# A change to a kernel

A Trainium2 kernel in raw Bass. Each change is traced through the code before it is run; then its result is given, and at the end why.

## The inputs

From the reference program:

~~~python
kernel_name = 'mk_xattn_ffn_d1_seqx_r4_ac5f2b'
~~~

The reference program's inputs, by name, type and shape:

~~~text
x: float32 [128, 128, 256]
ctx_1024: float32 [128, 128, 256]
L0_xattn_Wq: float32 [256, 256]
L0_xattn_bq: float32 [256]
L0_xattn_Wkv: float32 [256, 512]
L0_xattn_bkv: float32 [512]
L0_xattn_Wo: float32 [256, 256]
L0_xattn_bo: float32 [256]
L0_ffn_w_router: float32 [256]
L0_ffn_w_block: float32 [256, 256]
~~~

## The kernel

This version passes the check below. Parts that the changes do not touch are left out, as marked.

~~~python
import math
from contextlib import ExitStack
import concourse.bass as bass
from concourse import mybir
def cross_attention_routed_ffn(
    nc: bass.Bass,
    x: bass.AP,
    ctx_in: bass.AP,
    w_q: bass.AP,
    b_q: bass.AP,
    w_kv: bass.AP,
    b_kv: bass.AP,
    w_o: bass.AP,
    b_o: bass.AP,
    w_router: bass.AP,
    w_block: bass.AP,
    out: bass.AP,
):
    f32 = mybir.dt.float32
    f32r = mybir.dt.float32r
    ALU = mybir.AluOpType
    ACT = mybir.ActivationFunctionType
    AX = mybir.AxisListType
    B, T, E = x.shape
    H = 16
    D = E // H
    P = 128
    C = E // P
    J = 4
    KEEP = int(T * 0.75)
    DROP = T - KEEP
    EPS = 1e-5
    LOWEST = -3.4028234663852886e38
    SCALE = 1.0 / D ** 0.5
    assert T == P and E == C * P and B % 16 == 0 and DROP % 8 == 0
    GROUP = 8
    R = 16
    RX = 18
    LEAD = 8
    FIRST_QUAD = 8
    CUBIC = 0.044715
    SLOPE = (2.0 / math.pi) ** 0.5
    ZW = E + 2
    ctx = ExitStack()
    with ctx:
        def sb(name, shape, dt=f32):
            return ctx.enter_context(nc.sbuf_tensor(name, shape, dt))
        def sem(name):
            return ctx.enter_context(nc.semaphore(name))
# ... lines 50 to 57 left out
        v_sb = sb("v_sb", [P, 2, E])
# ... lines 59 to 110 left out
        ps_s = ctx.enter_context(nc.psum_tensor("ps_s", [P, J + 1, C, 2, T], f32))
        ps_t = ctx.enter_context(nc.psum_tensor("ps_t", [P, 512], f32))
        ps_a = ctx.enter_context(nc.psum_tensor("ps_a", [P, 512], f32))
        ps_q = ctx.enter_context(nc.psum_tensor("ps_q", [P, 512], f32))
# ... lines 115 to 119 left out
        def bank(b, j):
            return J if j == 0 and b % 2 == 1 else j
        def inputs_bank(b):
            return ps_a if b in (1, 3) else ps_t
        def keys_bank(b):
            return ps_fifth if b == 0 else ps_q
        def stripes(b):
            return (b // 4 - FIRST_QUAD // 4) // 2 * 256 + 256
        def has(b):
            return 0 <= b < B
        def upto(b):
            return min(b + 1, B)
        def pair(b):
            return b % R // 2
        def landed(b):
            return b // R * 16 + 16
        def pair_x(b):
            return b % RX // 2
        def landed_x(b):
            return b // RX * 16 + 16
        x_in = [sem(f"x_in{i}") for i in range(RX // 2)]
        c_in = [sem(f"c_in{i}") for i in range(8)]
        stored = [sem(f"stored{i}") for i in range(8)]
        w_in = {n: sem(f"w_{n}_in") for n in "qkvoz"}
        qk_bias_in, vo_bias_in = sem("qk_bias_in"), sem("vo_bias_in")
        const_ready = sem("const_ready")
# ... lines 146 to 170 left out
        recip_ready, recip_23_ready = sem("recip_ready"), sem("recip_23_ready")
        v_mm = sem("v_mm")
        v_ready = sem("v_ready")
        v_pad_ready = sem("v_pad_ready")
        a_mm = sem("a_mm")
        o_ready = sem("o_ready")
        o_mm = sem("o_mm")
        x1_ready = sem("x1_ready")
        xt_mm = sem("xt_mm")
        xt_hi_ready = sem("xt_hi_ready")
        xt_ready = sem("xt_ready")
        z_mm = sem("z_mm")
        z_ready = sem("z_ready")
        square_ready = sem("square_ready")
        factor_ready = sem("factor_ready")
        cubic_ready = sem("cubic_ready")
        tanh_ready = sem("tanh_ready")
        gelu_ready, gelu_sum_ready = sem("gelu_ready"), sem("gelu_sum_ready")
        score_mm = sem("score_mm")
        cand_ready = sem("cand_ready")
        top_found = sem("top_found")
        top_dropped = sem("top_dropped")
        keep_row_ready = sem("keep_row_ready")
        keep_mm = sem("keep_mm")
        keep_col_ready = sem("keep_col_ready")
        beta_ready = sem("beta_ready")
        u_ready, u_act_ready = sem("u_ready"), sem("u_act_ready")
        square_act_ready, gelu_dve_ready = sem("square_act_ready"), sem("gelu_dve_ready")
        final_ready = sem("final_ready")
        block = ctx.enter_context(nc.Block())
        U_ON_ACT = tuple(range(B - 13, B - 8)) + tuple(range(B - 5, B))
        SQUARE_ON_ACT, GELU_ON_DVE = B - 5, B - 7
        def u_on_act(b):
            return sum(1 for n in U_ON_ACT if n <= b)
        @block.sync
        def _(sp):
            def load_x(b):
                if b % 2 == 0 and has(b):
                    if has(b - RX):
                        sp.wait_ge(x1_ready, upto(b + 1 - RX))
                    sp.dma_start(x_sb[:, b % RX:b % RX + 2, :],
                                 x[b:b + 2, :, :].rearrange("b t e -> t b e")).then_inc(x_in[pair_x(b)], 16)
            def load_c(b):
                if b % 2 == 0 and has(b):
                    if has(b - 8):
                        sp.wait_ge(t_mm, upto(b - 7))
                    sp.dma_start(c_sb[:, b % 8:b % 8 + 2, :],
                                 ctx_in[b:b + 2, :, :].rearrange("b t e -> t b e")).then_inc(c_in[pair(b)], 16)
            def store(b):
                if b % 2 == 0 and has(b):
                    sp.wait_ge(final_ready, upto(b + 1))
                    sp.dma_start(out[b:b + 2, :, :].rearrange("b t e -> t b e"),
                                 z_sb[:, b % R:b % R + 2, 0:E]).then_inc(stored[pair(b)], 16)
            def queries_even_odd_of_pair(b):
                if b == 2:
                    sp.wait_ge(q_eo_zero, 1)
                if b == 4:
                    sp.wait_ge(q_eo_zero, 2)
                sp.wait_ge(q_raw_ready, b + 2)
                n, h = (b // 4) % 2, b % 4
                for par in range(2):
                    for j in range(J):
                        rows = slice(32 * j + D * par, 32 * j + D * par + D)
                        sp.dma_start(q_eo[rows, n, par, :, h:h + 2, :],
                                     q_raw[rows, :, h * T:(h + 2) * T]).then_inc(q_eo_pair_in[b], 16)
            def queries_even_odd(b, m):
                if has(b) and b >= FIRST_QUAD:
                    n = (b // 4) % 2
                    sp.wait_ge(q_raw_ready, b + 2 + 2 * m)
                    if m == 0:
                        sp.wait_ge(s_mm[J - 1], b - 4)
                    for par in range(2):
                        for j in range(J):
                            rows = slice(32 * j + D * par, 32 * j + D * par + D)
                            sp.dma_start(q_eo[rows, n, par, m, :, :], q_raw[rows, m, :]).then_inc(q_eo_in[n], 16)
            load_x(0)
            load_c(0)
            load_x(2)
            load_c(2)
            load_x(4)
            load_c(4)
            load_x(6)
            sp.dma_start(w_z_sb[:, :, 0:E], w_block.rearrange("(c p) e -> p c e", p=P)).then_inc(w_in["z"], 16)
            with nc.allow_non_contiguous_dma(reason="a vector of 256 elements, once"):
                sp.dma_start(w_z_sb[:, :, E:E + 1], w_router.rearrange("(c p a) -> p c a", p=P, a=1)).then_inc(w_in["z"], 16)
            sp.dma_start(bv_sb[:, :], b_kv[E:2 * E].rearrange("(a e) -> a e", a=1).to_broadcast([P, E])).then_inc(vo_bias_in, 16)
            sp.dma_start(bo_sb[:, :], b_o.rearrange("(a e) -> a e", a=1).to_broadcast([P, E])).then_inc(vo_bias_in, 16)
            load_x(8)
            sp.dma_start(w_o_sb[:, :, :], w_o.rearrange("(c p) e -> p c e", p=P)).then_inc(w_in["o"], 16)
            load_c(6)
            load_x(10)
            load_x(12)
            queries_even_odd_of_pair(2)
            load_c(8)
            load_x(14)
            load_c(10)
            queries_even_odd_of_pair(4)
            load_c(12)
            load_x(16)
            load_c(14)
            queries_even_odd_of_pair(6)
            for s in range(3, B + 18):
                if s % 4 == 0:
                    queries_even_odd(s + 4, 0)
                elif s % 4 == 1:
                    queries_even_odd(s + 3, 1)
                if s >= 4:
                    load_c(s + 12)
                store(s - 17)
                load_x(s + 15)
            for n in range(8):
                sp.wait_ge(stored[n], B)
        @block.tensor
        def _(pe):
            pe.wait_ge(const_ready, 1)
            def turn_identity(times):
                for n in range(times):
                    nc.tensor.transpose(ps_s[:, 0, 0, n % 2, :], ident[:, :], ident[:, :])
            turn_identity(24)
            def three_terms(dst, lhs, rhs):
                terms = [(a, b) for a, b in ((0, 0), (1, 0), (0, 1))]
                for c in range(C):
                    for n, (a, b) in enumerate(terms):
                        last = nc.tensor.matmul(dst, lhs(a, c), rhs(b, c), start=(c == 0 and n == 0),
                                                stop=(c == C - 1 and n == len(terms) - 1))
                return last
            def full_terms(dst, lhs, rhs):
                for c in range(C):
                    last = nc.tensor.matmul(dst, lhs(c), rhs(c), start=(c == 0), stop=(c == C - 1))
                return last
            def mean_of_block_weights():
                pe.wait_ge(w_in["z"], 32)
                pe.wait_ge(t_lo_ready, upto(3))
                full_terms(ps_mean, lambda c: minus_mean[:, :], lambda c: w_z_sb[:, c, :]).then_inc(w_mean_mm, 1)
            def queries_and_keys_ready(b):
                if b >= FIRST_QUAD:
                    if b % 4 == 0 and has(b):
                        pe.wait_ge(q_eo_in[(b // 4) % 2], stripes(b))
                elif b % 2 == 0:
                    if b == 0:
                        pe.wait_ge(q_raw_ready, upto(b + 1))
                    else:
                        pe.wait_ge(q_eo_pair_in[b], 128)
                    pe.wait_ge(k_ready, upto(b + 1))
            def inputs_ready(b):
                if has(b):
                    pe.wait_ge(xhat_ready, upto(b))
                    if b % 2 == 0:
                        pe.wait_ge(c_in[pair(b)], landed(b))
            def scores(b):
                if not has(b):
                    return
                r2, h = (b // 4) % 2, b % 4
                if b == 0:
                    queries_and_keys_ready(b)
                if has(b - 1):
                    pe.wait_ge(recip_23_ready, upto(b - 1))
                    pe.wait_ge(exp_ready[1], upto(b - 1))
                for c in range(C):
                    for j in range(J):
                        rows = slice(32 * j, 32 * j + 32)
                        mm = nc.tensor.matmul(ps_s[:, bank(b, j), c, :, :], k_sb[rows, r2, c, h * T:(h + 1) * T],
                                              q_eo[rows, r2, :, c, h, :], start=True, stop=True)
                        if c == C - 1:
                            mm.then_inc(s_mm[j], 1)
            def router_bank_free(b):
                if b % GROUP == 5 and has(b - 13):
                    pe.wait_ge(cand_ready, upto(b - 13 + 7))
                if b % GROUP == 1 and has(b - 17):
                    pe.wait_ge(keep_col_ready, upto(b - 17 + 7))
            def transpose_inputs(b, settled=False):
                if not has(b):
                    return
                if not settled:
                    inputs_ready(b)
                if has(b - LEAD - 4):
                    pe.wait_ge(z_ready, upto(b - LEAD - 4))
                elif 2 <= b <= 4:
                    pe.wait_ge(t_lo_ready, upto(b - 2))
                elif b > 4:
                    pe.wait_ge(t_lo_ready, upto(b - 1))
                for kind in range(2):
                    for c in range(C):
                        src = (xhat[:, b % 4, c * P:(c + 1) * P] if kind == 0
                               else c_sb[:, b % 8, c * P:(c + 1) * P])
                        n = kind * C + c
                        mm = nc.tensor.transpose(inputs_bank(b)[:, n * T:(n + 1) * T], src, ident[:, :])
                mm.then_inc(t_mm, 1)
            def transpose_x1(b, settled=False):
                if not has(b):
                    return
                if not settled:
                    pe.wait_ge(x1_ready, upto(b))
                slot = b + 3
                quad = slot // 4 * 4 + 4
                if has(quad):
                    pe.wait_ge((q_raw_ready, k_ready)[slot % 4 // 2], quad + 2 + slot % 2 * 2)
                else:
                    pe.wait_ge(xt_ready, upto(b - 1))
                for c in range(C):
                    mm = nc.tensor.transpose(ps_xt[:, c * T:(c + 1) * T], x1_sb[:, b % R, c * P:(c + 1) * P], ident[:, :])
                mm.then_inc(xt_mm, 1)
            def scaled_values_ready(b):
                pe.wait_ge(v_pad_ready, upto(b))
            def attention(b, settled=False):
                if not has(b):
                    return
                if not settled:
                    scaled_values_ready(b)
                if b == B - 2:
                    pe.wait_ge(v_ready, upto(b + 1))
                elif has(b - 1):
                    pe.wait_ge(x1_ready, upto(b - 1))
                for c in range(C):
                    for par in range(2):
                        for j in range(J):
                            mm = nc.tensor.matmul(ps_attn[32 * j:32 * j + 32, c * T:(c + 1) * T],
                                                  v_pad[:, b % 2, c * J + j, par:par + 2, :].rearrange("p a d -> p (a d)"),
                                                  e_sb[:, b % 3, j, c, par, :],
                                                  start=(par == 0), stop=(par == 1))
                mm.then_inc(a_mm, 1)
# ... lines 392 to 414 left out
                    pe.wait_ge(w_z_lo_ready, 1)
                three_terms(ps_z,
                            lambda a, c: (xt_hi, xt_lo)[a][:, b % 2, c * T:(c + 1) * T],
                            lambda a, c: (w_z_hi, w_z_lo)[a][:, c, :]).then_inc(z_mm, 1)
            def queries_or_keys_of_pair(b, kind):
                w = "qk"[kind]
                pe.wait_ge(t_lo_ready, upto(b + 1))
                if kind == 0 and b > 0:
                    pe.wait_ge(k_ready, upto(b - 1))
                elif b > 0:
                    pe.wait_ge(q_raw_ready, upto(b + 1))
                if b == 0:
                    pe.wait_ge(w_lo_ready[w], 1)
                n, h = (b // 4) % 3, b % 4
                for m in range(C):
                    mm = three_terms((ps_q, keys_bank(b))[kind][:, m * 2 * T:(m + 1) * 2 * T],
                                     lambda a, c: (w_hi, w_lo)[a][w][:, c, m * P:(m + 1) * P],
                                     lambda a, c: (t_hi, t_lo)[a][:, n, kind, c, h * T:(h + 2) * T])
                mm.then_inc((q_mm, k_mm)[kind], 2)
            def queries_or_keys(s):
                b, kind, m = s // 4 * 4 + 4, s % 4 // 2, s % 2
                if not has(b):
                    return
                w = "qk"[kind]
                pe.wait_ge(xt_ready, upto(s - 4))
                if kind == 0 and m == 0:
                    pe.wait_ge(t_lo_ready, upto(b + 3))
                mm = three_terms(ps_q[:, :],
                                 lambda a, c: (w_hi, w_lo)[a][w][:, c, m * P:(m + 1) * P],
                                 lambda a, c: (t_hi, t_lo)[a][:, (b // 4) % 3, kind, c, :])
                mm.then_inc((q_mm, k_mm)[kind], 2)
            def projection(b, settled=False):
                if not has(b):
                    return
                if not settled:
                    pe.wait_ge(o_ready, upto(b))
                pe.wait_ge(v_ready, upto(b + 1))
                if b == 0:
                    pe.wait_ge(w_in["o"], 16)
                full_terms(ps_proj,
                           lambda c: o_sb[:, b % 2, c * T:(c + 1) * T],
                           lambda c: w_o_sb[:, c, :]).then_inc(o_mm, 1)
            def candidates(b):
                if b % GROUP == 0 and has(b):
                    pe.wait_ge(z_ready, upto(b + 7))
                    pe.wait_ge(exp_ready[0], upto(b + 11))
                    r = b % R
                    nc.tensor.transpose(ps_cand, z_sb[:, r:r + GROUP, E], ident[:, :]).then_inc(score_mm, 8)
            def keep_columns(b):
                if b % GROUP == 0 and has(b):
                    pe.wait_ge(keep_row_ready, upto(b + 7))
                    pe.wait_ge(exp_ready[0], upto(b + 15))
                    nc.tensor.transpose(ps_keep, keep_row[:, :], ident[:, :]).then_inc(keep_mm, 8)
            transpose_inputs(0)
            transpose_inputs(1)
            turn_identity(6)
            transpose_inputs(2)
            queries_or_keys_of_pair(0, 0)
            queries_or_keys_of_pair(0, 1)
            transpose_inputs(3)
            scores(0)
            queries_or_keys_of_pair(2, 0)
            transpose_inputs(4)
            queries_or_keys_of_pair(2, 1)
            scores(1)
            mean_of_block_weights()
            transpose_inputs(5)
            values(0)
            transpose_inputs(6)
            queries_or_keys_of_pair(4, 0)
            transpose_inputs(7)
            queries_and_keys_ready(2)
            attention(0)
            for s in range(2, B - 1):
                sure = 20 <= s < B - 8
                scores(s)
                if s < 4:
                    transpose_inputs(2 * s + 4)
                values(s - 1)
                block_product(s - 4, sure)
                if s < 4:
                    queries_or_keys_of_pair(2 * s, 1)
                else:
                    queries_or_keys(s)
                keep_columns(s - 16)
                candidates(s - 12)
                projection(s - 2, sure)
                queries_and_keys_ready(s + 1)
                if s >= 4:
                    inputs_ready(s + LEAD)
                if sure:
                    scaled_values_ready(s - 1)
                transpose_x1(s - 3, sure)
                transpose_inputs(s + LEAD if s >= 4 else 2 * s + 5, s >= 4)
                router_bank_free(s + 1)
                attention(s - 1, sure)
                if s == 2:
                    queries_or_keys_of_pair(6, 0)
            scores(B - 1)
            values(B - 2)
            block_product(B - 5)
            projection(B - 3)
            transpose_x1(B - 4)
            values(B - 1)
            attention(B - 2)
            keep_columns(B - 16)
            transpose_x1(B - 3)
            block_product(B - 4)
            projection(B - 2)
            attention(B - 1)
            transpose_x1(B - 2)
            projection(B - 1)
            block_product(B - 3)
            transpose_x1(B - 1)
            block_product(B - 2)
            block_product(B - 1)
            candidates(B - 8)
            keep_columns(B - 8)
        @block.scalar
        def _(act):
            def weights_high(n):
                act.wait_ge(w_in[n], 16)
                nc.scalar.activation(w_hi[n][:, :, :], raw_w[n], ACT.Copy,
                                     scale=SCALE if n == "q" else 1.0).then_inc(w_hi_ready[n], 1)
            def block_weights_high():
                act.wait_ge(w_z_ready, 1)
                nc.scalar.copy(w_z_hi[:, :, :], w_z_sb[:, :, :]).then_inc(w_z_hi_ready, 1)
            def x1_high(b, settled=False):
                if has(b):
                    act.wait_ge(xt_mm, upto(b))
                    nc.scalar.copy(xt_hi[:, b % 2, :], ps_xt).then_inc(xt_hi_ready, 1)
            def exps(b, j, settled=False, halves=range(C)):
                if not has(b):
                    return
                if 0 in halves:
                    act.wait_ge(max_ready[j], upto(b))
                    if j == 3 and has(b - 3) and not settled:
                        act.wait_ge(a_mm, upto(b - 3))
                for c in halves:
                    for par in range(2):
                        h = c * 2 * J + 2 * j + par
                        last = nc.scalar.activation(e_sb[:, b % 3, j, c, par, :], ps_s[:, bank(b, j), c, par, :], ACT.Exp,
                                                    bias=neg_max[:, b % 4, h:h + 1],
                                                    accum_out=(ps_s[:, j, c, par, 0:1] if j >= 2 else
                                                               sums[:, b % 4, c, j, par:par + 1]))
                if C - 1 in halves:
                    last.then_inc(exp_ready[j], 1)
            def inputs_high(b):
                if has(b):
                    act.wait_ge(t_mm, upto(b))
                    n, h = (b // 4) % 3, b % 4
                    nc.scalar.copy(t_hi[:, n, :, :, h * T:(h + 1) * T].rearrange("p k c t -> p (k c) t"),
                                   inputs_bank(b)[:, :].rearrange("p (n t) -> p n t", t=T)).then_inc(t_hi_ready, 1)
            def attention_copy(b, settled=False):
                if has(b):
                    act.wait_ge(a_mm, upto(b))
                    if has(b - 2) and not settled:
                        act.wait_ge(o_mm, upto(b - 2))
                    nc.scalar.copy(o_sb[:, b % 2, :], ps_attn).then_inc(o_ready, 1)
            def gelu_square(b):
                act.wait_ge(z_ready, upto(b))
                if b - 4 < GELU_ON_DVE:
                    act.wait_ge(gelu_ready, upto(b - 4))
                else:
                    act.wait_ge(gelu_dve_ready, b - 4 - GELU_ON_DVE + 1)
                nc.scalar.activation(g_sb[:, b % 4, :], z_sb[:, b % R, 0:E], ACT.Square).then_inc(square_act_ready, 1)
            def unprocessed(b):
                g, k, r = (b // GROUP) % 2, b % GROUP, b % R
                act.wait_ge(beta_ready, upto(b))
                act.wait_ge(xt_mm, upto(b))
                nc.scalar.activation(x1_sb[:, r, :], x1_sb[:, r, :], ACT.Identity, bias=beta[:, g, k:k + 1],
                                     scale=alpha[:, g, k:k + 1]).then_inc(u_act_ready, 1)
            def gelu_tanh(b):
                if has(b):
                    act.wait_ge(cubic_ready, upto(b))
                    nc.scalar.activation(g_sb[:, b % 4, :], g_sb[:, b % 4, :], ACT.Tanh, scale=SLOPE).then_inc(tanh_ready, 1)
            def first_queries_even_odd():
                act.wait_ge(q_mm, upto(1))
                act.wait_ge(bq_even_odd_ready, 2)
                for c in range(C):
                    for par in range(2):
                        last = nc.scalar.activation(q_eo[:, 0, par, c, 0:2, :].rearrange("p h t -> p (h t)"),
                                                    ps_q[:, c * 2 * T:(c + 1) * 2 * T], ACT.Identity,
                                                    bias=bq_even_odd[:, par, c:c + 1], scale=head_mask[:, par:par + 1])
                last.then_inc(q_raw_ready, 2)
            act.dma_start(raw_w["q"], w_q.rearrange("(c p) e -> p c e", p=P)).then_inc(w_in["q"], 16)
            act.dma_start(raw_w["k"], w_kv[:, 0:E].rearrange("(c p) e -> p c e", p=P)).then_inc(w_in["k"], 16)
            with nc.allow_non_contiguous_dma(reason="vectors of 256 elements, once"):
                act.dma_start(bq_sb[:, :], b_q.rearrange("(c p) -> p c", p=P)).then_inc(qk_bias_in, 16)
                act.dma_start(bk_sb[:, :], b_kv[0:E].rearrange("(c p) -> p c", p=P)).then_inc(qk_bias_in, 16)
            act.dma_start(raw_w["v"], w_kv[:, E:2 * E].rearrange("(c p) e -> p c e", p=P)).then_inc(w_in["v"], 16)
            weights_high("q")
            weights_high("k")
# ... lines 608 to 624 left out
            for s in range(2, B):
                sure = 20 <= s < B - 1
                x1_high(s - 4, sure)
                if s == 3:
                    inputs_high(9)
                elif s >= 4:
                    inputs_high(s + LEAD - 1)
                attention_copy(s - 2, sure)
                exps(s - 1, 0)
                gelu_tanh(s - 7)
                if s < 4:
                    inputs_high(2 * s + 4)
                exps(s, 3, sure)
                exps(s, 2)
                exps(s, 1)
# ... lines 640 to 668 left out
        def _(dve):
            def even_odd_mask():
                dve.wait_ge(const_ready, 1)
                nc.vector.tensor_reduce(head_mask[:, :], ident[:, :].rearrange("p (g q d) -> p q g d", q=2, d=D), AX.XY,
                                        ALU.add).then_inc(head_mask_ready, 1)
            def query_bias():
                dve.wait_ge(qk_bias_in, 32)
                nc.vector.tensor_scalar(bq_sb[:, :], bq_sb[:, :], SCALE, None, ALU.mult).then_inc(bq_scaled, 1)
                dve.wait_ge(bq_scaled, 1)
                dve.wait_ge(head_mask_ready, 1)
                for par in range(2):
                    nc.vector.tensor_scalar(bq_even_odd[:, par, :], bq_sb[:, :], head_mask[:, par:par + 1], None,
                                            ALU.mult).then_inc(bq_even_odd_ready, 1)
            def weights_low(n):
                dve.wait_ge(w_hi_ready[n], 1)
                nc.vector.scalar_tensor_tensor(w_lo[n][:, :, :], raw_w[n], SCALE if n == "q" else 1.0,
                                               w_hi[n][:, :, :].bitcast(f32), ALU.mult,
                                               ALU.subtract).then_inc(w_lo_ready[n], 1)
            def centre_block_weights():
                dve.wait_ge(w_mean_mm, 1)
                for c in range(C):
                    last = nc.vector.tensor_tensor(w_z_sb[:, c, :], w_z_sb[:, c, :], ps_mean, ALU.add)
                last.then_inc(w_z_ready, 1)
            def maxima(b, j):
                if not has(b):
                    return
                dve.wait_ge(s_mm[j], upto(b))
                nc.vector.tensor_reduce(neg_max[:, b % 4, :].rearrange("p (c j q) -> p j c q", c=C, j=J)[:, j, :, :],
                                        ps_s[:, bank(b, j), :, :, :], AX.X, ALU.max, negate=True).then_inc(max_ready[j], 1)
            def block_weights_low():
                dve.wait_ge(w_z_hi_ready, 1)
                nc.vector.tensor_tensor(w_z_lo[:, :, :], w_z_sb[:, :, :], w_z_hi[:, :, :].bitcast(f32),
                                        ALU.subtract).then_inc(w_z_lo_ready, 1)
            def x1_low(b):
                if has(b):
                    dve.wait_ge(xt_hi_ready, upto(b))
                    nc.vector.tensor_tensor(xt_lo[:, b % 2, :], ps_xt, xt_hi[:, b % 2, :].bitcast(f32),
                                            ALU.subtract).then_inc(xt_ready, 1)
            def residual(b, settled=False):
                if has(b):
                    dve.wait_ge(o_mm, upto(b))
                    if not settled:
                        dve.wait_ge(xb_ready, upto(b))
                    nc.vector.tensor_tensor(x1_sb[:, b % R, :], ps_proj, x_sb[:, b % RX, :],
                                            ALU.add).then_inc(x1_ready, 1)
            def stats2_of_pair(b):
                if b % 2 == 0 and has(b):
                    dve.wait_ge(x1_ready, upto(b + 1))
                    nc.vector.bn_stats(st2[:, pair(b), :],
                                       x1_sb[:, b % R:b % R + 2, :].rearrange("p q e -> p e q")).then_inc(st2_ready, 2)
            def stats2_of_one(b):
                dve.wait_ge(x1_ready, upto(b))
                nc.vector.bn_stats(st2_one[:, b % 2, :], x1_sb[:, b % R, :]).then_inc(st2_one_ready, 1)
            def aggregate2_of_one(b):
                dve.wait_ge(st2_one_ready, b - (B - 2) + 1)
                nc.vector.bn_aggr(mean_var_one[:, b % R, :], st2_one[:, b % 2, :]).then_inc(mean_var_one_ready, 1)
            def stats1_of_pair(b):
                if b % 2 == 0 and has(b):
                    dve.wait_ge(x_in[pair_x(b)], landed_x(b))
                    nc.vector.bn_stats(st1[:, pair(b), :],
                                       x_sb[:, b % RX:b % RX + 2, :].rearrange("p q e -> p e q")).then_inc(st1_ready, 2)
            def inverse_sums_23(b):
                if has(b):
                    dve.wait_ge(exp_ready[2], upto(b))
                    nc.vector.reciprocal(recip[:, b % 4, :].rearrange("p (c j q) -> p j c q", c=C, j=J)[:, 2:4, :, :],
                                         ps_s[:, 2:4, :, :, 0]).then_inc(recip_23_ready, 1)
            def inverse_sums_01(b):
                if has(b):
                    dve.wait_ge(exp_ready[0], upto(b))
                    nc.vector.reciprocal(recip[:, b % 4, :].rearrange("p (c j q) -> p c j q", c=C, j=J)[:, :, 0:2, :],
                                         sums[:, b % 4, :, :, :]).then_inc(recip_ready, 1)
            def inputs_low(b):
                if has(b):
                    n, h = (b // 4) % 3, b % 4
                    dve.wait_ge(t_hi_ready, upto(b))
                    part = (slice(None), n, slice(None), slice(None), slice(h * T, (h + 1) * T))
                    nc.vector.tensor_tensor(t_lo[part].rearrange("p k c t -> p (k c) t"),
                                            inputs_bank(b)[:, :].rearrange("p (n t) -> p n t", t=T),
                                            t_hi[part].rearrange("p k c t -> p (k c) t").bitcast(f32),
                                            ALU.subtract).then_inc(t_lo_ready, 1)
            def queries_of_pair(b):
                dve.wait_ge(q_mm, b + 2)
                if b == 2:
                    dve.wait_ge(bq_scaled, 1)
                if b == 6:
                    dve.wait_ge(q_eo_pair_in[2], 128)
                h = b % 4
                nc.vector.tensor_tensor(q_raw[:, :, h * T:(h + 2) * T], ps_q[:, :].rearrange("p (c t) -> p c t", c=C),
                                        bq_sb[:, :].rearrange("p (c a) -> p c a", a=1).to_broadcast([P, C, 2 * T]),
                                        ALU.add).then_inc(q_raw_ready, 2)
            def keys_of_pair(b):
                dve.wait_ge(k_mm, b + 2)
                if b == 0:
                    dve.wait_ge(qk_bias_in, 32)
                n, h = (b // 4) % 2, b % 4
                nc.vector.tensor_tensor(k_sb[:, n, :, h * T:(h + 2) * T],
                                        keys_bank(b)[:, :].rearrange("p (c t) -> p c t", c=C),
                                        bk_sb[:, :].rearrange("p (c a) -> p c a", a=1).to_broadcast([P, C, 2 * T]),
                                        ALU.add).then_inc(k_ready, 2)
            def queries(b, m):
                if has(b):
                    dve.wait_ge(q_mm, b + 2 + 2 * m)
                    if b == FIRST_QUAD:
                        dve.wait_ge(q_eo_pair_in[4], 128)
                        dve.wait_ge(q_eo_pair_in[6], 128)
                    else:
                        dve.wait_ge(q_eo_in[(b // 4 - 1) % 2], stripes(b - 4))
                    nc.vector.tensor_scalar(q_raw[:, m, :], ps_q[:, :], bq_sb[:, m:m + 1], None,
                                            ALU.add).then_inc(q_raw_ready, 2)
            def keys(b, m):
                if has(b):
                    dve.wait_ge(k_mm, b + 2 + 2 * m)
                    dve.wait_ge(s_mm[J - 1], b - 4)
                    nc.vector.tensor_scalar(k_sb[:, (b // 4) % 2, m, :], ps_q[:, :], bk_sb[:, m:m + 1], None,
                                            ALU.add).then_inc(k_ready, 2)
            def values_and_bias(b, settled=False):
                if has(b):
                    dve.wait_ge(v_mm, upto(b))
                    if b == 0:
                        dve.wait_ge(vo_bias_in, 32)
                    if has(b - 2) and not settled:
                        dve.wait_ge(v_pad_ready, upto(b - 2))
                    nc.vector.tensor_tensor(v_sb[:, b % 2, :], ps_v, bv_sb[:, :], ALU.add).then_inc(v_ready, 1)
            def product_scaled(b):
                if has(b):
                    dve.wait_ge(z_mm, upto(b))
                    dve.wait_ge(rstd2_ready, upto(b))
                    if b % 2 == 0 and has(b - R):
                        dve.wait_ge(stored[pair(b)], landed(b - R))
                    if b == 0:
                        dve.wait_ge(w_lo_ready["v"], 1)
                    nc.vector.tensor_scalar(z_sb[:, b % R, :], ps_z, rstd2[:, b % R:b % R + 1], None,
                                            ALU.mult).then_inc(z_ready, 1)
            def gelu_product(b):
                dve.wait_ge(tanh_ready, upto(b))
                nc.vector.scalar_tensor_tensor(z_sb[:, b % R, 0:E], g_sb[:, b % 4, :], 1.0, z_sb[:, b % R, 0:E],
                                               ALU.add, ALU.mult).then_inc(gelu_dve_ready, 1)
            def router(b, step):
                if b % GROUP or not has(b):
                    return
                if step == 0:
                    dve.wait_ge(score_mm, upto(b + 7))
                    nc.vector.tensor_scalar(cand[:, :], ps_cand[:, ::-1], -1.0, None, ALU.mult).then_inc(cand_ready, 8)
                elif step <= 8:
                    rnd, replace = divmod(step - 1, 2)
                    if replace:
                        dve.wait_ge(top_found, b + 2 * rnd + 2)
                        nc.vector.match_replace(cand[:, :], top8[:, :], cand[:, :], LOWEST).then_inc(top_dropped, 2)
                    else:
                        if rnd == 0:
                            dve.wait_ge(cand_ready, b + 8)
                        else:
                            dve.wait_ge(top_dropped, b + 2 * rnd)
                        nc.vector.max(top8[:, :], cand[:, :]).then_inc(top_found, 2)
                elif step == 9:
                    dve.wait_ge(top_dropped, b + 8)
                    if has(b - 1):
                        dve.wait_ge(keep_mm, b)
                    nc.vector.tensor_scalar(keep_row[0:GROUP, ::-1], cand[:, :], LOWEST, None, ALU.is_gt).then_inc(keep_row_ready, 8)
                elif step == 10:
                    dve.wait_ge(keep_mm, b + 8)
                    dve.wait_ge(rstd2_ready, b + 8)
                    g, r = (b // GROUP) % 2, b % R
                    nc.vector.scalar_tensor_tensor(drop_rstd[:, g, :], ps_keep[:, 0:GROUP], -1.0, rstd2[:, r:r + GROUP], ALU.add, ALU.mult)
                    nc.vector.tensor_scalar(half_keep[:, g, :], ps_keep[:, 0:GROUP], 0.5, None, ALU.mult).then_inc(keep_col_ready, 8)
            def final(b, settled=False):
                if has(b):
                    if b in U_ON_ACT:
                        dve.wait_ge(u_act_ready, u_on_act(b))
                    else:
                        dve.wait_ge(u_ready, b + 1 - u_on_act(b))
                    if settled:
                        pass
                    elif b < GELU_ON_DVE:
                        dve.wait_ge(gelu_ready, upto(b))
                    else:
                        dve.wait_ge(gelu_dve_ready, b - GELU_ON_DVE + 1)
                    k, r = b % GROUP, b % R
                    nc.vector.scalar_tensor_tensor(z_sb[:, r, 0:E], z_sb[:, r, 0:E], half_keep[:, (b // GROUP) % 2, k:k + 1],
                                                   x1_sb[:, r, :], ALU.mult, ALU.add).then_inc(final_ready, 1)
            even_odd_mask()
            stats1_of_pair(0)
            weights_low("q")
            stats1_of_pair(2)
            weights_low("k")
            inputs_low(0)
            inputs_low(1)
            query_bias()
            stats1_of_pair(4)
            inputs_low(2)
            nc.vector.memset(v_pad[:, :, :, :, :], 0.0).then_inc(v_pad_zero, 1)
            keys_of_pair(0)
            inputs_low(3)
            for j in (3, 2, 1, 0):
                maxima(0, j)
            queries_of_pair(2)
            weights_low("v")
            inputs_low(4)
            inverse_sums_23(0)
            keys_of_pair(2)
            stats1_of_pair(6)
            maxima(1, 3)
            maxima(1, 2)
            centre_block_weights()
            inverse_sums_01(0)
            maxima(1, 1)
            inputs_low(5)
            values_and_bias(0)
            maxima(1, 0)
            inputs_low(6)
            inverse_sums_23(1)
            stats1_of_pair(8)
            queries_of_pair(4)
            inputs_low(7)
            stats1_of_pair(10)
            for s in range(2, B):
                sure = 20 <= s < B - 1
                x1_low(s - 4)
                if s == 3:
                    block_weights_low()
                    inputs_low(9)
                elif s >= 4:
                    inputs_low(s + LEAD - 1)
                router(s - 13, 2)
                router(s - 14, 4)
                router(s - 15, 6)
                router(s - 16, 8)
                maxima(s, 3)
                maxima(s, 2)
                router(s - 16, 9)
                values_and_bias(s - 1, sure)
                if s < 4:
                    inputs_low(2 * s + 4)
                product_scaled(s - 4)
                inverse_sums_01(s - 1)
                maxima(s, 1)
                if s < 4:
                    keys_of_pair(2 * s)
                elif s % 4 < 2:
                    queries(s // 4 * 4 + 4, s % 2)
                router(s - 16, 10)
                router(s - 12, 0)
                if s >= 4 and s % 4 >= 2:
                    keys(s // 4 * 4 + 4, s % 2)
                residual(s - 2, sure)
                maxima(s, 0)
                if s == 2:
                    queries_of_pair(6)
                if s == B - 1:
                    values_and_bias(B - 1)
                router(s - 12, 1)
                router(s - 13, 3)
                router(s - 14, 5)
                router(s - 15, 7)
                inverse_sums_23(s)
                final(s - 16, sure)
                stats2_of_pair(s - 3)
                if s >= 4:
                    stats1_of_pair(s + 12)
                if s < 4:
                    stats1_of_pair(2 * s + 8)
            router(B - 16, 8)
            x1_low(B - 4)
            router(B - 16, 9)
            inverse_sums_01(B - 1)
            router(B - 16, 10)
            x1_low(B - 3)
            product_scaled(B - 4)
            gelu_product(B - 7)
            residual(B - 2)
            stats2_of_one(B - 2)
            aggregate2_of_one(B - 2)
            final(B - 16)
            final(B - 15)
            x1_low(B - 2)
            gelu_product(B - 6)
            residual(B - 1)
            stats2_of_one(B - 1)
            aggregate2_of_one(B - 1)
            product_scaled(B - 3)
            x1_low(B - 1)
            final(B - 14)
            gelu_product(B - 5)
            product_scaled(B - 2)
            final(B - 13)
            final(B - 12)
            gelu_product(B - 4)
            product_scaled(B - 1)
            final(B - 11)
            for step in range(9):
                router(B - 8, step)
            router(B - 8, 9)
            gelu_product(B - 3)
            router(B - 8, 10)
            gelu_product(B - 2)
            gelu_product(B - 1)
            final(B - 10)
            final(B - 9)
            for b in range(B - 8, B):
                final(b)
        @block.gpsimd
        def _(pool):
            nc.gpsimd.memset(ident[:, :], 0.0).then_inc(mask_step, 1)
            nc.gpsimd.memset(keep_row[:, :], 0.0).then_inc(mask_step, 1)
            nc.gpsimd.memset(minus_half[:, :], -0.5).then_inc(mask_step, 1)
            nc.gpsimd.memset(w_z_sb[:, :, E + 1:E + 2], 0.0).then_inc(mask_step, 1)
            nc.gpsimd.memset(minus_mean[:, :], -1.0 / E).then_inc(mask_step, 1)
            pool.wait_ge(mask_step, 5)
            nc.gpsimd.affine_select(out=ident[:, :], in_=ident[:, :], compare_op=ALU.not_equal, fill=1.0, base=0,
                                    pattern=[[-1, P]], channel_multiplier=1).then_inc(const_ready, 1)
            nc.gpsimd.memset(q_eo[:, 0, :, :, 2:4, :], 0.0).then_inc(q_eo_zero, 1)
            def rstd1_of_pair(b):
                if b % 2 == 0 and has(b):
                    r = slice(b % R, b % R + 2)
                    pool.wait_ge(st1_ready, upto(b + 1))
                    nc.gpsimd.tensor_scalar(ve1[:, r], m2_1[:, r], 1.0 / E, EPS, ALU.mult, ALU.add).then_inc(ve1_ready, 2)
                    nc.gpsimd.tensor_scalar(neg_m1[:, r], mean1[:, r], -1.0, None, ALU.mult)
                    pool.wait_ge(ve1_ready, upto(b + 1))
                    nc.gpsimd.tensor_tensor(rstd1[:, r], ve1[:, r], minus_half[:, :], ALU.pow).then_inc(rstd1_ready, 2)
            def normalise(b, settled=False):
                if has(b):
                    r, rx = b % R, b % RX
                    pool.wait_ge(rstd1_ready, upto(b))
                    if has(b - 4) and not settled:
                        pool.wait_ge(t_mm, upto(b - 4))
                    nc.gpsimd.tensor_scalar(xhat[:, b % 4, :], x_sb[:, rx, :], neg_m1[:, r:r + 1], rstd1[:, r:r + 1],
                                            ALU.add, ALU.mult).then_inc(xhat_ready, 1)
            def input_and_bias(b):
                if has(b):
                    pool.wait_ge(xhat_ready, upto(b))
                    if b == 0:
                        pool.wait_ge(vo_bias_in, 32)
                    nc.gpsimd.tensor_tensor(x_sb[:, b % RX, :], x_sb[:, b % RX, :], bo_sb[:, :],
                                            ALU.add).then_inc(xb_ready, 1)
            def values_over_sums(b, settled=False):
                if has(b):
                    pool.wait_ge(recip_ready, upto(b))
                    if not settled:
                        pool.wait_ge(v_ready, upto(b))
                    if has(b - 2) and not settled:
                        pool.wait_ge(a_mm, upto(b - 2))
                    nc.gpsimd.tensor_tensor(v_pad[:, b % 2, :, 0:3:2, :],
                                            v_sb[:, b % 2, :].rearrange("p (g q d) -> p g q d", q=2, d=D),
                                            recip[:, b % 4, :].rearrange("p (g q a) -> p g q a", q=2, a=1)
                                            .to_broadcast([P, H // 2, 2, D]),
                                            ALU.mult).then_inc(v_pad_ready, 1)
            def rstd2_of_pair(b):
                if b % 2 == 0 and has(b):
                    r = slice(b % R, b % R + 2)
                    pool.wait_ge(st2_ready, upto(b + 1))
                    nc.gpsimd.tensor_scalar(ve2[:, r], m2_2[:, r], 1.0 / E, EPS, ALU.mult, ALU.add).then_inc(ve2_ready, 2)
                    pool.wait_ge(ve2_ready, upto(b + 1))
                    nc.gpsimd.tensor_tensor(rstd2[:, r], ve2[:, r], minus_half[:, :], ALU.pow).then_inc(rstd2_ready, 2)
            def rstd2_of_one(b):
                pool.wait_ge(mean_var_one_ready, b - (B - 2) + 1)
                nc.gpsimd.tensor_scalar(ve2[:, b % R:b % R + 1], m2_2[:, b % R:b % R + 1], 1.0, EPS,
                                        ALU.mult, ALU.add).then_inc(ve2_ready, 1)
                pool.wait_ge(ve2_ready, upto(b))
                nc.gpsimd.tensor_tensor(rstd2[:, b % R:b % R + 1], ve2[:, b % R:b % R + 1], minus_half[:, 0:1],
                                        ALU.pow).then_inc(rstd2_ready, 1)
            def gelu_square(b, settled=False):
                if has(b):
                    pool.wait_ge(z_ready, upto(b))
                    if has(b - 4) and not settled:
                        pool.wait_ge(gelu_ready, upto(b - 4))
                    nc.gpsimd.tensor_tensor(g_sb[:, b % 4, :], z_sb[:, b % R, 0:E], z_sb[:, b % R, 0:E],
                                            ALU.mult).then_inc(square_ready, 1)
            def gelu_factor(b):
                if has(b):
                    if b < SQUARE_ON_ACT:
                        pool.wait_ge(square_ready, upto(b))
                    else:
                        pool.wait_ge(square_act_ready, b - SQUARE_ON_ACT + 1)
                    nc.gpsimd.tensor_scalar(g_sb[:, b % 4, :], g_sb[:, b % 4, :], CUBIC, 1.0,
                                            ALU.mult, ALU.add).then_inc(factor_ready, 1)
            def gelu_cubic(b):
                if has(b):
                    pool.wait_ge(factor_ready, upto(b))
                    nc.gpsimd.tensor_tensor(g_sb[:, b % 4, :], g_sb[:, b % 4, :], z_sb[:, b % R, 0:E],
                                            ALU.mult).then_inc(cubic_ready, 1)
            def gelu_sum(b):
                if has(b):
                    pool.wait_ge(tanh_ready, upto(b))
                    nc.gpsimd.tensor_scalar(g_sb[:, b % 4, :], g_sb[:, b % 4, :], 1.0, 1.0,
                                            ALU.add, ALU.mult).then_inc(gelu_sum_ready, 1)
            def gelu_product(b):
                if has(b):
                    pool.wait_ge(gelu_sum_ready, upto(b))
                    nc.gpsimd.tensor_tensor(z_sb[:, b % R, 0:E], g_sb[:, b % 4, :], z_sb[:, b % R, 0:E],
                                            ALU.mult).then_inc(gelu_ready, 1)
            def scale_and_shift(b):
                if b % GROUP == 0 and has(b):
                    g, r = (b // GROUP) % 2, b % R
                    pool.wait_ge(keep_col_ready, upto(b + 7))
                    nc.gpsimd.tensor_tensor(beta[:, g, :], drop_rstd[:, g, :], mean2[:, r:r + GROUP], ALU.mult)
                    nc.gpsimd.tensor_scalar(alpha[:, g, :], drop_rstd[:, g, :], -1.0, 1.0, ALU.mult, ALU.add).then_inc(beta_ready, 8)
            def unprocessed(b, settled=False):
                if has(b):
                    g, k, r = (b // GROUP) % 2, b % GROUP, b % R
                    pool.wait_ge(beta_ready, upto(b))
                    if not settled:
                        pool.wait_ge(xt_mm, upto(b))
                    nc.gpsimd.tensor_scalar(x1_sb[:, r, :], x1_sb[:, r, :], alpha[:, g, k:k + 1], beta[:, g, k:k + 1],
                                            ALU.mult, ALU.add).then_inc(u_ready, 1)
            rstd1_of_pair(0)
            normalise(0)
            normalise(1)
            rstd1_of_pair(2)
            normalise(2)
            normalise(3)
            rstd1_of_pair(4)
            normalise(4)
            normalise(5)
            input_and_bias(0)
            input_and_bias(1)
            nc.gpsimd.memset(q_eo[:, 1, :, :, :, :], 0.0).then_inc(q_eo_zero, 1)
            rstd1_of_pair(6)
            normalise(6)
            normalise(7)
            pool.wait_ge(v_pad_zero, 1)
            values_over_sums(0)
            rstd1_of_pair(8)
            normalise(8)
            input_and_bias(2)
            input_and_bias(3)
            for s in range(2, 4):
                values_over_sums(s - 1)
                normalise(2 * s + 5)
                rstd1_of_pair(2 * s + 6)
                normalise(2 * s + 6)
                input_and_bias(s + 2)
            rstd2_of_pair(0)
            for s in range(4, B):
                sure = 20 <= s < B - 1
                normalise(s + LEAD + 1, sure)
                rstd1_of_pair(s + 10)
                gelu_square(s - 5, sure)
                values_over_sums(s - 1, sure)
                scale_and_shift(s - 16)
                unprocessed(s - 16, sure)
                gelu_factor(s - 5)
                gelu_sum(s - 7)
                input_and_bias(s + 2)
                rstd2_of_pair(s - 3)
                gelu_cubic(s - 5)
                gelu_product(s - 7)
            gelu_factor(B - 5)
            scale_and_shift(B - 16)
            values_over_sums(B - 1)
            gelu_cubic(B - 5)
            unprocessed(B - 16)
            unprocessed(B - 15)
            rstd2_of_one(B - 2)
            gelu_factor(B - 4)
            gelu_cubic(B - 4)
            unprocessed(B - 14)
            rstd2_of_one(B - 1)
            gelu_factor(B - 3)
            gelu_cubic(B - 3)
            gelu_factor(B - 2)
            gelu_cubic(B - 2)
            gelu_factor(B - 1)
            gelu_cubic(B - 1)
            scale_and_shift(B - 8)
            for b in range(B - 8, B - 5):
                unprocessed(b)
_INS = ["x", "ctx_1024", "L0_xattn_Wq", "L0_xattn_bq", "L0_xattn_Wkv", "L0_xattn_bkv", "L0_xattn_Wo", "L0_xattn_bo",
        "L0_ffn_w_router", "L0_ffn_w_block"]
def kernel(**inputs):
    import numpy as _np
    import concourse.bacc as _bacc
    from concourse import mybir as _mybir
    from concourse.bass_utils import run_bass_kernel_spmd as _run
    nc = _bacc.Bacc("TRN2", target_bir_lowering=False, num_devices=1)
    arrays, args = {}, []
    for name in _INS:
        a = _np.ascontiguousarray(inputs[name])
        arrays[f"in_{name}"] = a
        args.append(nc.dram_tensor(f"in_{name}", a.shape, _mybir.dt.from_np(a.dtype), kind="ExternalInput").ap())
    shape = inputs["x"].shape
    args.append(nc.dram_tensor("out", shape, _mybir.dt.float32, kind="ExternalOutput").ap())
    cross_attention_routed_ffn(nc, *args)
    r = _run(nc, [arrays], core_ids=[0])
    return r.results[0]["out"]
~~~

## The check

Each version is built for the chip and then run in the instruction-level simulator with its race detector on. The run must end, and the outputs must be finite and agree with the reference within bounds. A version can fail by a data race, a semaphore race, a deadlock, NaN or inf, wrong values, a read of memory that it has not written, or a refusal by the build. The simulator fills memory that was never written with NaN and refuses most reads of bytes that still belong to an earlier tile.

## Change 1, to the kernel above

~~~diff
--- before.py
+++ after.py
@@ -260,10 +260,11 @@
             load_c(6)
             load_x(10)
             load_x(12)
+            sp.wait_ge(w_in["v"], 16)
+            load_c(8)
+            load_c(10)
             queries_even_odd_of_pair(2)
-            load_c(8)
             load_x(14)
-            load_c(10)
             queries_even_odd_of_pair(4)
             load_c(12)
             load_x(16)
@@ -502,12 +503,10 @@
                 queries_and_keys_ready(s + 1)
                 if s >= 4:
                     inputs_ready(s + LEAD)
-                if sure:
-                    scaled_values_ready(s - 1)
                 transpose_x1(s - 3, sure)
                 transpose_inputs(s + LEAD if s >= 4 else 2 * s + 5, s >= 4)
                 router_bank_free(s + 1)
-                attention(s - 1, sure)
+                attention(s - 1)
                 if s == 2:
                     queries_or_keys_of_pair(6, 0)
             scores(B - 1)
@@ -899,8 +898,8 @@
                 values_and_bias(s - 1, sure)
                 if s < 4:
                     inputs_low(2 * s + 4)
+                inverse_sums_01(s - 1)
                 product_scaled(s - 4)
-                inverse_sums_01(s - 1)
                 maxima(s, 1)
                 if s < 4:
                     keys_of_pair(2 * s)
@@ -1100,10 +1099,10 @@
             rstd2_of_pair(0)
             for s in range(4, B):
                 sure = 20 <= s < B - 1
+                values_over_sums(s - 1, sure)
                 normalise(s + LEAD + 1, sure)
                 rstd1_of_pair(s + 10)
                 gelu_square(s - 5, sure)
-                values_over_sums(s - 1, sure)
                 scale_and_shift(s - 16)
                 unprocessed(s - 16, sure)
                 gelu_factor(s - 5)
~~~

### Trace

1. Hunks in order.
   - SP preamble: adds a wait on `w_in["v"]`, and moves `load_c(8)` and `load_c(10)` ahead of `queries_even_odd_of_pair(2)` (`c_sb` slots 0-3, `c_in[4]`, `c_in[5]`, `t_mm`).
   - PE loop: drops the early `scaled_values_ready(s - 1)`. `attention(s - 1)` now makes that wait itself (`v_pad_ready`, `ps_xt`, `ps_t`).
   - DVE loop: `inverse_sums_01(s - 1)` moves before `product_scaled(s - 4)` (`recip`, `sums`, `ps_z`, `z_sb`).
   - Pool loop: `values_over_sums(s - 1, sure)` moves before `normalise`, `rstd1_of_pair` and `gelu_square`.

2. SP: can the new wait stall for ever? ACT issues the `raw_w["v"]` DMA with increment 16 before `weights_high("q")` and with no preceding wait. The wait for 16 is the full count of that single DMA, so it ends.

3. SP: are the early loads safe and reachable? `load_c(8)` waits `t_mm >= 2`, and slots 0 and 1 were read by transposes 0 and 1. `load_c(10)` waits `t_mm >= 4`, and slots 2 and 3 were read by transposes 2 and 3. Transpose 3 follows the pair-0 products and needs `c_in[1]`, `xhat_ready >= 4` and `t_lo_ready >= 2`. All come from loads already issued. It needs no even/odd copy of pair 2, so no cycle forms. `c_in[4]` and `c_in[5]` each receive one 16-increment here.

4. PE: `transpose_x1(s - 3, True)` skips `x1_ready`. Did the removed wait supply it? Take s=20: transpose_x1(17) needs `x1_ready >= 18`. `attention(18)` at s=19 executed `pe.wait_ge(x1_ready, upto(b - 1))`, which is 18. For later sure steps, attention(s-2) likewise waits for s-2, exactly the count needed. The readers of `ps_xt` for s-4 are covered by `xt_ready` in `queries_or_keys(s)`.

5. PE: does `transpose_inputs(28, True)` at s=20 lose an order? Its input waits remain in `inputs_ready(28)`. It waits `z_ready >= 17`. DVE `product_scaled(16)` follows `inputs_low(27)`, which itself waited for ACT's high copy. `ps_t` is therefore free. The DVE swap leaves that order intact.

6. PE: `attention(19)` now waits `v_pad_ready >= 20` directly. That event follows `recip_ready >= 20` and `exp_ready[0] >= 20`. ACT's attention_copy(18) precedes exps(19, 0), so `e_sb`, `v_pad` and the old `ps_attn` contents are ordered. The x1 wait for 19 stays too. `projection(18, True)` lies before the removed wait and never used it in that trip. Its remaining coverage may involve values or block_product, whose lines are left out; the diff changes neither.

7. DVE: does the early reciprocal break the settled Pool read? Pool skips `v_ready` in `values_over_sums(19, True)`. The new order is still `values_and_bias(19)`, then `inverse_sums_01(19)`, so `recip_ready >= 20` follows the `v_sb` write. Its skipped `a_mm >= 18` is supplied by `exp_ready[0] >= 20`, behind attention_copy(18), which waits `a_mm >= 19`. `recip_ready` no longer implies `z_ready` for s-4, but each Pool `gelu_square` keeps its own `z_ready` wait.

8. Pool: v_pad_ready for s-1 no longer implies this trip's normalise or square. Who could have used that? PE waits `xhat_ready` explicitly, and ACT tanh waits `cubic_ready`. DVE `residual(s - 2, True)` skips `xb_ready`: at s=20, `input_and_bias(18)` ran in Pool trip 16, while `v_pad_ready >= 19`, waited at PE s=19, belongs to Pool trip 19. `values_and_bias(19, True)` needs v_pad of 17, also supplied by the PE wait in attention(18) before values(19).

9. Pool settled `gelu_square(15)` at trip 20 needs product(11), made in trip 18. In trip 19, `gelu_cubic(14)` waits on `factor_ready` from `gelu_factor(14)`, issued after that product. Pool queue order is FIFO per core per the Trainium skill's GPSIMD page, and both uses keep each core on its own partitions. The move changes none of this. Settled normalise(29) overwrites the slot of 25, transposed at PE s=17, far behind `recip_ready >= 20`.

10. Is there a cycle from Pool waiting earlier? First trip s=4: values_over_sums(3) wants `recip_ready >= 4`. DVE gets there after inputs_low(11), whose transpose needs xhat 11, normalised in Pool trip 3. PE s=4 needs xhat 12, also from trip 3. A middle trip s=20 needs xhat 27 and 28, from trips 18 and 19. DVE no longer needs z of s-4 before the reciprocal. Last trip s=B-1: recip for B-2 needs v of B-2 and exp of B-2, none from Pool trip B-1; v_pad of B-4 was made in trip B-3.

11. The tails are textually unchanged. s=B-8 to B-2 has PE unsettled with its own v_pad wait, while DVE and Pool remain settled until B-2; the step 7 orders hold there by DVE's issue order and the `a_mm` wait in ACT's attention_copy, and the step 8 orders because PE attention waits v_pad in every trip.

12. No fault is found. The riskiest access is the settled `ps_xt` transpose without the early v_pad wait, closed by `pe.wait_ge(x1_ready, upto(b - 1))` of the preceding attention. Values are unchanged arithmetic. The forecast is a pass, with small doubt left to the unprinted lines.

Verdict before the run: it passes the check (chance of passing: 90 in 100).

### Result

The version passed the check. It also gave the right result on a Trainium2 chip.

## Why change 1 passed

A near version failed with a data race:

~~~text
RaceCondition: Single-core race (core 0)
READ(v_sb) without proper synchronization with prior op WRITE(v_sb) which is DVE instruction #296, but this READ is only synchronized with DVE instructions through #295.
Prior Instruction I-13643 : DVE TensorTensor wait:S[v_mm]>=20 out=[dt.float32@v_sb_set+256:[[512, 128], [1, 256]]] in=[dt.float32@ps_a_set+256:[[512, 128], [1, 256]], dt.float32@bv_sb_set:[[256, 128], [1, 256]]] op=AluOpType.add  update:S[v_ready]++1
[cut]
~~~

From that version to this one:

~~~diff
--- before.py
+++ after.py
@@ -896,8 +896,8 @@
                 maxima(s, 2)
                 router(s - 16, 9)
-                inverse_sums_01(s - 1)
                 values_and_bias(s - 1, sure)
                 if s < 4:
                     inputs_low(2 * s + 4)
+                inverse_sums_01(s - 1)
                 product_scaled(s - 4)
                 maxima(s, 1)
~~~

The easiest place to break is Pool's settled `values_over_sums`. From `s = 20` it skips `pool.wait_ge(v_ready, upto(b))` and keeps `pool.wait_ge(recip_ready, upto(b))`. That wait covers the `v_sb` write only if DVE issues `values_and_bias(s - 1, sure)` before `inverse_sums_01(s - 1)`. This version moves the reciprocal ahead of `product_scaled(s - 4)` but still behind `values_and_bias`, so `recip_ready >= 20` follows both. The deciding order comes from the code. DVE's strict FIFO queue is in the Trainium skill's tensor engine page.

The near version puts the reciprocal first. Its message names the `v_sb` write with `S[v_mm]>=20`, offset 256: batch 19, slot 1, the first settled trip. The read is synchronized only through #295, one instruction short of #296. The reader's instruction is not printed; it is likely Pool's `values_over_sums(19, True)`, with #295 likely the reciprocal.

Pool's earlier call keeps the same waits. PE's removed early wait is replaced by the one inside `attention(s - 1)`. The settled `transpose_x1(s - 3, sure)` is covered by `pe.wait_ge(x1_ready, upto(b - 1))` in the previous trip's attention.

The trace in hindsight. The forecast was right. Step 7 decided it: `values_and_bias(19)` precedes `inverse_sums_01(19)`, so `recip_ready >= 20` covers the skipped `v_ready`, the very order the near run breaks. Step 4 closes the PE side: attention(18) at s=19 waits `x1_ready >= 18`, what transpose_x1(17) needs. Step 6 left the settled `projection(18, True)` to `values` and `block_product`, whose lines are partly left out. Step 12 ranked the `ps_xt` transpose as riskiest, though the near run failed at `v_sb`. The result settles the doubt about unprinted lines for the check, and one right result was obtained on a chip.

To carry over. When a producer's signal moves on a queue while its consumer skips a direct wait in steady state, list every write the consumer takes on trust from that signal and check that each is still issued ahead of it. Test the first trip in which the direct wait is skipped.
